# A change to a kernel

A Trainium2 kernel in raw Bass. Each change is traced through the code before it is run; then its result is given, and at the end why.

## The inputs

From the reference program:

~~~python
kernel_name = 'mk_seq_preln_d2_jaxref_r8_3d6d4e'
~~~

The reference program's inputs, by name, type and shape:

~~~text
L0_attn_x: float32 [1, 2048, 128]
L0_attn_w_qkv: float32 [384, 128]
L0_attn_w_proj: float32 [128, 128]
L0_attn_q_norm_w: float32 [8]
L0_attn_k_norm_w: float32 [8]
L0_ffn_w_freq_real: float32 [128, 128]
L0_ffn_w_freq_imag: float32 [128, 128]
L0_ffn_bias: float32 [128]
L1_attn_Wq: float32 [128, 128]
L1_attn_bq: float32 [128]
L1_attn_Wk: float32 [128, 128]
L1_attn_bk: float32 [128]
L1_attn_Wv: float32 [128, 128]
L1_attn_bv: float32 [128]
L1_attn_Wo: float32 [128, 128]
L1_attn_bo: float32 [128]
L1_attn_stdp: float32 [16]
L1_ffn_Wq: float32 [128, 2560]
L1_ffn_Wkv: float32 [128, 5120]
L1_ffn_Ws: float32 [128, 40]
L1_ffn_Wd: float32 [128, 40]
L1_ffn_Wo: float32 [64, 640]
~~~

## The kernel

This version passes the check below. Parts that the changes do not touch are left out, as marked.

~~~python
from contextlib import ExitStack
import numpy as np
import concourse.bass as bass
from concourse import mybir
F32 = mybir.dt.float32
F32R = mybir.dt.float32r
BF16 = mybir.dt.bfloat16
ALU = mybir.AluOpType
ACT = mybir.ActivationFunctionType
AX = mybir.AxisListType
P = 128
T = 2048
NT = T // P
D = 128
CH = 512
NC = T // CH
TPC = CH // P
H0, D0 = 16, 8
GH = 4
NG = H0 // GH
H1, E1, D1 = 8, 5, 64
TOP = 3
# ... lines 23 to 36 left out
def preparation0():
    out, late = [], None
    for g in range(NG):
        out += [(("stagek", g), 3), (("k", g, 0), 1), (("k", g, 1), 1)]
        if late:
            out.append((late, 1))
        out += [(("stageq", g), 3), (("q", g, 0), 1)]
        if g == 0:
            out += [(("rest", 0), 1), (("rest", 1), 1)]
        late = None
        for c in range(NC):
            if c + 1 < NC:
                out.append((("q", g, c + 1), 1))
            if c + 2 < NC:
                out.append((("k", g, c + 2), 1))
            items = []
            for i in range(TPC):
                for b in range(c + 1):
                    n = min(GH, TPC // (i + 1)) if b == c else 1
                    items += [(("max", g, c, i, b, h, n), 1) for h in range(0, GH, n)]
            if late:
                items.insert(5, (late, 1))
            out += items + [(("m", g, c), 0.5)]
            late = ("q2", g, c)
    return out + [(late, 1)]
def preparation1():
    out = []
    for h in range(H1):
        u = U1 * h
# ... lines 66 to 71 stand in the diff
            out += [(end + STAGE1[0], ("hi", h, c)), (end + STAGE1[1], ("lo", h, c))]
            out += [(end + STAGE1[2] + 0.3 * w, ("t", h, c, w)) for w in range(3)]
        for c in range(NC):
            end = u + M1 * c - MAX1
            start = end - M1 if c > 1 else u - MAX1 + 0.4 if c else u - U1 + PROJ1[1] + STAGE1[2] + 0.9
            items = [("max", h, TPC * c + i, b) for i in range(TPC) for b in range(NC)]
# ... lines 78 to 80 left out
def paced(preparation, units):
    places = {("q2", 0, c): MAX0[c] for c in range(NC)}
    places |= {("q2", g, NC - 1): units * g + MAX0[-1] for g in range(1, NG)}
    at, knots, costs = 0.0, [(0.0, -30.0)], []
    for step, cost in preparation:
        if step in places:
            knots.append((at, places[step]))
        costs.append(at)
        at += cost
    return [(float(np.interp(a, *zip(*knots))), step) for a, (step, _) in zip(costs, preparation)]
def merge(preparation, units, foreground):
    seq, i = [], 0
    for u in range(2 * units):
        while i < len(preparation) and preparation[i][0] < u / 2:
            seq.append(preparation[i][1])
            i += 1
        seq += foreground(u // 2, u % 2)
    assert i == len(preparation)
    return seq
class Ring:
    def __init__(self, seq, by_dve, by_act):
        self.turn, self.read, self.by_act, self.order = {}, {}, by_act, []
        counts = {True: 0, False: 0}
        for step in seq:
            if step[0] in by_dve + by_act:
                a = step[0] in by_act
                counts[a] += 1
                self.turn[step], self.read[step] = len(self.order), counts[a]
                self.order.append(step)
    def bank(self, step):
        return RING[self.turn[step] % len(RING)]
def build(nc, A):
    ctx = ExitStack()
    with ctx:
        def sem(name):
            return ctx.enter_context(nc.semaphore(name))
        def sbuf(stack, name, shape, dt=F32):
            return stack.enter_context(nc.sbuf_tensor(name, shape, dt))
        ps = ctx.enter_context(nc.psum_tensor("ps", [P, 8, CH], F32))
        x = sbuf(ctx, "x", [P, NT, D])
        ident = sbuf(ctx, "ident", [P, P])
        eps = sbuf(ctx, "eps", [P, 2])
        stats = sbuf(ctx, "stats", [P, NT, 6])
        meanvar = sbuf(ctx, "meanvar", [P, NT, 2])
# ... lines 125 to 130 stand in the diff
        masksb = s0("masksb", [P, 2, P], BF16)
        wqkv = s0("wqkv", [P, 3 * D])
        wproj = s0("wproj", [P, D])
        normw = s0("normw", [P, 2, D0])
# ... lines 135 to 160 stand in the diff
        rotating.close()
        kM1 = s0("kM1", [P, GH, T], F32R)
        kM = (kM0, kM1)
# ... lines 164 to 187 stand in the diff
        gate = s1("gate", [P, NT, 2, H1, E1])
        maskd = s1("maskd", [P, NT, H1, E1])
# ... lines 190 to 203 stand in the diff
        gt = s1("gt", [P, 2, 3, E1, D1])
        gs = s1("gs", [P, 3, 2, D1])
# ... lines 206 to 211 stand in the diff
        onm = s1("onm", [P, TPC, E1, D1])
        rd1 = s1("rd1", [P, TPC])
        mxp1 = s1("mxp1", [P, TPC, NC])
# ... lines 215 to 225 left out
        s_load1 = sem("s_load1")
# ... lines 227 to 233 left out
        s_mv = sem("s_mv")
        s_std = sem("s_std")
        s_xn = sem("s_xn")
        s_tp = sem("s_tp")
        s_xnT = sem("s_xnT")
# ... lines 239 to 245 left out
        s_stagev = sem("s_stagev")
        s_turn0 = sem("s_turn0")
        s_read0d = sem("s_read0d")
# ... lines 249 to 253 left out
        s_sc = sem("s_sc")
        s_exp = sem("s_exp")
        s_av = sem("s_av")
        s_oT = sem("s_oT")
        s_pj = sem("s_pj")
# ... lines 259 to 264 stand in the diff
        s_lq = sem("s_lq")
        s_g1 = sem("s_g1")
        s_g2 = sem("s_g2")
        s_gate = sem("s_gate")
        s_wh = sem("s_wh")
        s_gadd = sem("s_gadd")
# ... lines 271 to 279 left out
        s_oT1 = sem("s_oT1")
        s_z = sem("s_z")
# ... lines 282 to 288 stand in the diff
            seq = []
            k = u // 2 - 2
            if u % 2 == 0 and 0 <= k < N0 * NG:
# ... lines 292 to 298 left out
        def foreground1(u, half):
# ... lines 300 to 306 left out
            if 0 <= u - 4 < U1 * H1 and (u - 3) % M1 == 0:
                seq.append(("F", (u - 3) // M1 - 1))
            return seq
# ... lines 310 to 325 stand in the diff
            eng.wait_ge(a if step[0] in ring.by_act else d, ring.read[step])
        def wait_turn(eng, ring, step):
# ... lines 328 to 333 stand in the diff
            hh = slice(H0 * i + hs.start, H0 * i + hs.stop)
            a = qkv[:, :, 0:2 * D].rearrange("p n (h d) -> p n h d", d=D0)[:, :, hh, :]
# ... lines 336 to 338 left out
        def norm_and_rotate(eng, order_after, hs):
            half = D0 // 2
            parts = [heads(i, hs) for i in range(2)]
            for a, m, t, w, cos, sin in parts:
                ins = eng.tensor_tensor(a, a, m.unsqueeze(3).to_broadcast(list(a.shape)), ALU.mult)
            order_after(ins)
            for a, m, t, w, cos, sin in parts:
                ins = eng.tensor_tensor(a, a, w, ALU.mult)
            order_after(ins)
            for a, m, t, w, cos, sin in parts:
                eng.tensor_tensor(t[:, :, :, 0:half], a[:, :, :, 0:half], sin, ALU.mult)
                ins = eng.tensor_tensor(t[:, :, :, half:D0], a[:, :, :, half:D0], sin, ALU.mult)
# ... lines 351 to 355 left out
            for a, m, t, w, cos, sin in parts:
                eng.tensor_tensor(a[:, :, :, 0:half], a[:, :, :, 0:half], t[:, :, :, half:D0], ALU.subtract)
                ins = eng.tensor_tensor(a[:, :, :, half:D0], a[:, :, :, half:D0], t[:, :, :, 0:half], ALU.add)
# ... lines 359 to 361 left out
        def _(sp):
# ... lines 363 to 368 left out
            sp.dma_start(masks[:], A["masks"].rearrange("a p q -> p a q")).then_inc(s_load, 16)
            sp.dma_start(wproj[:], A["wprojT"]).then_inc(s_load, 16)
            sp.dma_start(dft[:], A["dft"].rearrange("a p q -> p a q")).then_inc(s_load, 16)
# ... lines 372 to 378 stand in the diff
                sp.dma_start(blin[:, i, :], A[name].partition_broadcast(P)).then_inc(s_load1, 16)
            sp.dma_start(bqcol[:], A["lbq"].rearrange("(p a) -> p a", a=1)).then_inc(s_load1, 16)
            sp.dma_start(stdp[:, 0, :], A["stdp"].partition_broadcast(P)).then_inc(s_load1, 16)
            sp.dma_start(blockm[:], A["blockm"]).then_inc(s_load1, 16)
            sp.dma_start(wgate[:, 0, :], A["Ws"]).then_inc(s_load1, 16)
            sp.dma_start(wgate[:, 1, :], A["Wd"]).then_inc(s_load1, 16)
            for i in range(3):
# ... lines 386 to 392 stand in the diff
                c0 = h * E1 * D1
                sp.dma_start(wraw[:, 0, :], A["Wq"][:, c0:c0 + E1 * D1]).then_inc(s_w, 16)
# ... lines 395 to 403 left out
        def _(pe):
            def transpose_tiles(src, ready, count):
                for c in range(NC):
                    pe.wait_ge(ready, count(c))
                    for i in range(TPC):
                        n = TPC * c + i
                        mm = pe.transpose(ps[:, c, P * i:P * (i + 1)], src[:, n, :], ident[:])
                    mm.then_inc(s_tp, 1)
# ... lines 412 to 429 left out
            def take(ring, step):
                turn = ring.turn[step]
                if turn >= len(RING):
                    wait_read(pe, ring, ring.order[turn - len(RING)])
                return ring.bank(step)
# ... lines 435 to 439 left out
            for step in SEQ0:
# ... lines 441 to 483 left out
                elif kind == "V":
# ... lines 485 to 491 left out
                    for h in range(GH):
                        u = 2 * k + h // 2
                        mm = pe.matmul(ps[32 * h:32 * h + 32, ACC, off:CH], stagev[:, g % 2, jt, h, :],
# ... lines 495 to 497 left out
                elif kind == "F":
                    _, g, c = step
                    m = g * NC + c
# ... lines 501 to 513 stand in the diff
                    wait_read(pe, ring0, ("at" if kind == "pj" else "lt", c))
                    for i in range(TPC):
                        n = TPC * c + i
# ... lines 517 to 572 stand in the diff
                    pe.matmul(o, xl[:, t], wh[:, j, :], start=False, stop=True).then_inc(s_turn1, 1)
                elif kind == "t":
# ... lines 575 to 578 left out
                elif kind == "max":
                    _, h, it, b = step
                    bank = take(ring1, step)
# ... lines 582 to 636 left out
                elif kind == "y":
                    n = step[1]
                    bank = take(ring1, step)
                    wait_read(pe, ring1, ("zt", n))
                    for i in range(3):
                        r = min(P, E1 * D1 - P * i)
                        mm = pe.matmul(ps[:, bank, 0:D], zT[0:r, n % 2, i, :], wout[0:r, i, :],
                                       start=i == 0, stop=i == 2)
                    mm.then_inc(s_turn1, 1)
# ... lines 646 to 660 stand in the diff
            act.wait_ge(s_ms, 1)
            nc.scalar.activation(msg[:, :, :, 0:GH], msg[:, :, :, 0:GH], ACT.Sqrt, bias=eps[:, 1:2],
                                 scale=1.0 / D0).then_inc(s_rms, 1)
            act.wait_ge(s_mixw, 1)
# ... lines 665 to 670 stand in the diff
                if kind in ("k", "q", "q2"):
                    _, g, c = step
                    wait_turn(act, ring0, step)
# ... lines 674 to 687 left out
                elif kind == "S":
# ... lines 689 to 694 left out
                    nc.scalar.activation(pbuf0[:, u % NP0, :, off:CH], ps[:, b:b + 2, off:CH], ACT.Exp,
                                         scale=float(D0) ** -0.5).then_inc(s_exp, 1)
                elif kind == "O":
# ... lines 698 to 702 left out
                    nc.scalar.activation(oT[:, m % 2, :], ps[:, ACC, :], ACT.Copy).then_inc(s_oT, 1)
                elif step == ("rest", 0):
# ... lines 705 to 742 stand in the diff
                                         h_qk[:, 1, tiles, :].unsqueeze(2).to_broadcast([P, TPC, 2, D1]), ACT.Copy)
                    nc.scalar.activation(sq1[:, :, 0:D1].bitcast(F32R), h_qk[:, 0, tiles, :],
# ... lines 745 to 786 left out
        def _(dve):
            v = nc.vector
            order = [0]
            def link(ins):
# ... lines 791 to 824 stand in the diff
            dve.wait_ge(s_qkvev, NT)
            def squares(hs):
                for i in range(2):
                    a, _, t, _, _, _ = heads(i, hs)
                    ins = v.tensor_tensor(t, a, a, ALU.mult)
# ... lines 830 to 842 left out
            for step in SEQ0:
# ... lines 844 to 888 left out
                elif kind == "F":
# ... lines 890 to 895 left out
                    dst = xn[:, TPC * c:TPC * (c + 1), 32 * g:32 * (g + 1)].rearrange("p n (h d) -> p n h d", d=D0)
                    v.tensor_tensor(dst, o[:, :, :, 0:D0], rden[:].unsqueeze(3).to_broadcast([P, TPC, GH, D0]),
                                    ALU.mult).then_inc(s_read0d, 1)
                elif kind in ("pj", "mix"):
                    c = step[1]
                    xc = x[:, TPC * c:TPC * (c + 1), :]
                    wait_turn(dve, ring0, step)
                    v.tensor_tensor(xc, ps[:, ring0.bank(step), :].rearrange("p (n d) -> p n d", n=TPC), xc,
                                    ALU.add).then_inc(s_read0d, 1)
                    wait_read(dve, ring0, step)
# ... lines 906 to 1009 stand in the diff
                        wait_turn(dve, ring1, ("proj", h - 1, NT - 1, 2))
                    link(v.tensor_copy(wh[:], wraw[:]))
                    v.tensor_tensor(wl[:], wraw[:], wh[:].bitcast(F32), ALU.subtract).then_inc(s_wh, 1)
                elif kind == "proj":
                    _, h, n, j = step
# ... lines 1015 to 1024 stand in the diff
                    dve.wait_ge(s_hi1, NC * h + c + 1)
                    v.tensor_tensor(sk2[:, :, 0:D1], h_qk[:, 1, tiles, :], sk1[:, :, 0:D1], ALU.subtract)
# ... lines 1027 to 1075 left out
        def _(pool):
            g_ = nc.gpsimd
            order = [0]
            def link(ins):
                order[0] += 1
                ins.then_inc(s_pool, 1)
                pool.wait_ge(s_pool, order[0])
# ... lines 1083 to 1090 left out
            for g in range(NG):
# ... lines 1092 to 1097 left out
                if g >= 2:
                    pool.wait_ge(s_av, N0 * (g - 1))
# ... lines 1100 to 1111 stand in the diff
                    if h >= 2 and n == 0:
                        pool.wait_ge(s_av1, U1 * (h - 1))
# ... lines 1114 to 1185 left out
~~~

## The check

Each version is built for the chip and then run in the instruction-level simulator with its race detector on. The run must end, and the outputs must be finite and agree with the reference within bounds. A version can fail by a data race, a semaphore race, a deadlock, NaN or inf, wrong values, a read of memory that it has not written, or a refusal by the build. The simulator fills memory that was never written with NaN and refuses most reads of bytes that still belong to an earlier tile.

## Change 1, to the kernel above

~~~diff
--- before.py
+++ after.py
@@ -66,6 +66,8 @@
         out.append((u - U1 - 4, ("w", h)))
         start, step = u - U1 + PROJ1[0], (PROJ1[1] - PROJ1[0]) / NT
         for n in range(NT):
+            if h == 0 and n % TPC == 0:
+                out.append((start + step * n, ("gates", n // TPC)))
             out += [(start + step * (n + j / 3), ("proj", h, n, j)) for j in range(3)]
         for c in range(NC):
             end = start + step * TPC * (c + 1)
@@ -125,6 +127,16 @@
         std = sbuf(ctx, "std", [P, NT])
         rstd = sbuf(ctx, "rstd", [P, NT])
         oT = sbuf(ctx, "oT", [P, 2, CH])
+        fold = sbuf(ctx, "fold", [P, D1])
+        ones = sbuf(ctx, "ones", [P, 1])
+        wgate = sbuf(ctx, "wgate", [P, 2, H1 * E1])
+        wout = sbuf(ctx, "wout", [P, 3, D])
+        wlin = sbuf(ctx, "wlin", [P, 4, D])
+        blin = sbuf(ctx, "blin", [P, 3, D])
+        bqcol = sbuf(ctx, "bqcol", [P, 1])
+        stdp = sbuf(ctx, "stdp", [P, 3, H0])
+        blockm = sbuf(ctx, "blockm", [P, D])
+        bd = sbuf(ctx, "bd", [P, 3, D])
         l0 = ExitStack()
         s0 = lambda name, shape, dt=F32: sbuf(l0, name, shape, dt)
         identb = s0("identb", [P, P], BF16)
@@ -135,26 +147,35 @@
         rope = s0("rope", [P, NT, 2, D0 // 2])
         mix = s0("mix", [P, P])
         bias0 = s0("bias0", [P, D])
-        xn = s0("xn", [P, NT, D])
-        xnT = s0("xnT", [P, T])
-        qkv = s0("qkv", [P, NT, 3 * D])
         ms = s0("ms", [P, NT, 2 * H0])
+        mxp = s0("mxp", [P, TPC, GH, NC])
+        mx = s0("mx", [P, TPC, GH])
+        rden = s0("rden", [P, TPC, GH])
         stageq = s0("stageq", [P, NT, GH, 32])
         stagek = s0("stagek", [P, NT, GH, 32])
         stagev = s0("stagev", [P, 2, NT, GH, 32])
         qT = s0("qT", [P, 2, T], F32R)
-        mxp = s0("mxp", [P, TPC, GH, NC])
-        mx = s0("mx", [P, TPC, GH])
-        rden = s0("rden", [P, TPC, GH])
-        rotating = ExitStack()
-        sp_ = lambda name, shape, dt=F32: sbuf(rotating, name, shape, dt)
-        masks = sp_("masks", [P, 2, P])
-        dft = sp_("dft", [P, 2, P])
-        ndft = sp_("ndft", [P, P])
-        wfreq = sp_("wfreq", [P, 2, P])
-        ab = sp_("ab", [P, 2, P])
-        rotating.close()
+        early = ExitStack()
+        se = lambda name, shape, dt=F32: sbuf(early, name, shape, dt)
+        masks = se("masks", [P, 2, P])
+        dft = se("dft", [P, 2, P])
+        ndft = se("ndft", [P, P])
+        wfreq = se("wfreq", [P, 2, P])
+        ab = se("ab", [P, 2, P])
+        early.close()
         pbuf0 = s0("pbuf0", [P, NP0, 2, CH])
+        xn = s0("xn", [P, NT, D])
+        xnT = s0("xnT", [P, T])
+        linear = ExitStack()
+        lt = sbuf(linear, "lt", [P, 2, 2, CH])
+        aT = sbuf(linear, "aT", [P, T])
+        linear.close()
+        qkv = s0("qkv", [P, NT, 3 * D])
+        linear = ExitStack()
+        qfT = sbuf(linear, "qfT", [P, T])
+        kf = sbuf(linear, "kf", [P, NT, D])
+        vf = sbuf(linear, "vf", [P, NT, D + 2])
+        linear.close()
         kM0 = s0("kM0", [P, GH, T], F32R)
         rotating = ExitStack()
         tmp = sbuf(rotating, "tmp", [P, NT, 2 * H0, D0])
@@ -164,24 +185,6 @@
         l0.close()
         l1 = ExitStack()
         s1 = lambda name, shape, dt=F32: sbuf(l1, name, shape, dt)
-        fold = s1("fold", [P, D1])
-        ones = s1("ones", [P, 1])
-        wgate = s1("wgate", [P, 2, H1 * E1])
-        wout = s1("wout", [P, 3, D])
-        lin = ExitStack()
-        sl = lambda name, shape, dt=F32: sbuf(lin, name, shape, dt)
-        wlin = sl("wlin", [P, 4, D])
-        blin = sl("blin", [P, 3, D])
-        bqcol = sl("bqcol", [P, 1])
-        stdp = sl("stdp", [P, 3, H0])
-        blockm = sl("blockm", [P, D])
-        bd = sl("bd", [P, 3, D])
-        qfT = sl("qfT", [P, T])
-        lt = sl("lt", [P, 2, 2, CH])
-        kf = sl("kf", [P, NT, D])
-        vf = sl("vf", [P, NT, D + 2])
-        aT = sl("aT", [P, T])
-        lin.close()
         z = s1("z", [P, NT, E1, D1])
         xh = s1("xh", [P, T], F32R)
         xl = s1("xl", [P, T], F32R)
@@ -190,14 +193,6 @@
         wraw = s1("wraw", [P, 3, E1 * D1])
         wh = s1("wh", [P, 3, E1 * D1], F32R)
         wl = s1("wl", [P, 3, E1 * D1], F32R)
-        ranking = ExitStack()
-        sr = lambda name, shape, dt=F32: sbuf(ranking, name, shape, dt)
-        y_n = sr("y_n", [P, NT, D])
-        y_nT = sr("y_nT", [P, T])
-        beats = sr("beats", [P, 2, 2 * NT * H1, E1 - 1])
-        sig = sr("sig", [P, NT, 2, H1, E1])
-        rank = sr("rank", [P, NT, 2, H1, E1])
-        ranking.close()
         final = ExitStack()
         zT = sbuf(final, "zT", [P, 2, 3, P])
         final.close()
@@ -206,6 +201,12 @@
         gsum = s1("gsum", [P, 3, D1])
         h_qk = s1("h_qk", [P, 2, NT, D1])
         h_v = s1("h_v", [P, 2, NT, D1])
+        ranking = ExitStack()
+        sr = lambda name, shape, dt=F32: sbuf(ranking, name, shape, dt)
+        beats = sr("beats", [P, 2, 2 * TPC * H1, E1 - 1])
+        sig = sr("sig", [P, NT, 2, H1, E1])
+        rank = sr("rank", [P, NT, 2, H1, E1])
+        ranking.close()
         pbuf1 = s1("pbuf1", [P, NP1, 2, CH])
         den = s1("den", [P, 2, 2, CH])
         on = s1("on", [P, TPC, D1])
@@ -259,6 +260,8 @@
         s_res = sem("s_res")
         s_mixw = sem("s_mixw")
         s_mixc = sem("s_mixc")
+        s_gaddv = sem("s_gaddv")
+        s_xl = sem("s_xl")
         s_lin = sem("s_lin")
         s_lind = sem("s_lind")
         s_lina = sem("s_lina")
@@ -282,7 +285,6 @@
         STEPS0 = [(c, jt) for c in range(NC) for jt in range(TPC * (c + 1))]
         N0 = len(STEPS0)
         LAST0 = [TPC * (c + 1) * (c + 2) // 2 for c in range(NC)]
-        LN_LIN, LN_FFN1 = 1, 2
         def foreground0(u, half):
             if half == 0:
                 return [("S", u)] if u < 2 * N0 * NG else []
@@ -310,16 +312,25 @@
         after0 = []
         for c in range(NC):
             u = 2 * (N0 * (NG - 1) + LAST0[c] + 3) + 1
-            for i, kind in enumerate(("at", "pj", "sd", "ln", "lt", "mix")):
+            for i, kind in enumerate(("at", "pj", "sd", "ln", "lt", "mix", "sd2", "ln2", "lt2")):
                 after0.append((u + 1.8 + 1.6 * i, (kind, c)))
+            u += 1.8 + 1.6 * 9
+            i = 3 * c
+            for a, step in enumerate((("lin", i), ("lin", i + 1), ("ex", i), ("el", i), ("lin", i + 2), ("ex", i + 1),
+                                      ("el", i + 1), ("ex", i + 2), ("el", i + 2))):
+                after0.append((u + 0.8 * a, step))
         after1 = []
         for n in range(NT):
             u = U1 * (H1 - 1) + M1 * (n // TPC + 1) + 3
             after1 += [(u + 3 + n % TPC, ("zt", n)), (u + 4.5 + n % TPC, ("y", n))]
         by_place = lambda steps: sorted(steps, key=lambda p: p[0])
-        SEQ0 = merge(by_place(paced(preparation0(), 2 * N0) + after0), 2 * N0 * NG + 24, foreground0)
+        SEQ0 = merge(by_place(paced(preparation0(), 2 * N0) + after0), 2 * N0 * NG + 36, foreground0)
+        NORM = {step: i for i, step in enumerate(
+            [s for s in SEQ0 if s[0] in ("sd", "sd2")] + [("sd3", c) for c in range(NC)])}
+        assert [s for s in SEQ0 if s[0] in ("pj", "mix")] == [
+            ({"sd": "pj", "sd2": "mix"}[s[0]], s[1]) for s in NORM if s[0] != "sd3"]
         SEQ1 = merge(by_place(preparation1() + after1), U1 * H1 + 16, foreground1)
-        ring0 = Ring(SEQ0, ("max", "F", "pj", "mix"), ("k", "q", "q2", "at", "lt"))
+        ring0 = Ring(SEQ0, ("max", "F", "pj", "mix", "lin"), ("k", "q", "q2", "at", "lt", "lt2"))
         ring1 = Ring(SEQ1, ("proj", "max", "F", "y"), ("t", "q2", "zt"))
         def wait_read(eng, ring, step):
             a, d = (s_read0a, s_read0d) if ring is ring0 else (s_read1a, s_read1d)
@@ -328,6 +339,11 @@
             eng.wait_ge(s_turn0 if ring is ring0 else s_turn1, ring.turn[step] + 1)
         def diag(c, jt):
             return max(0, P * (jt - TPC * c))
+        def wait_experts(eng, m):
+            if m < NT and m % 2:
+                eng.wait_ge(s_gaddv, (m + 1) // 2)
+            else:
+                eng.wait_ge(s_gadd, m // 2 + 1 if m < NT else m - NT // 2 + 1)
         first, rest = slice(0, GH), slice(GH, H0)
         def heads(i, hs):
             n = hs.stop - hs.start
@@ -372,7 +388,6 @@
             sp.dma_start(wfreq[:, 0, :], A["wre"]).then_inc(s_load, 16)
             sp.dma_start(wfreq[:, 1, :], A["wim"]).then_inc(s_load, 16)
             sp.dma_start(bias0[:], A["bias0"].partition_broadcast(P)).then_inc(s_load, 16)
-            sp.wait_ge(s_res, NC)
             for i, name in enumerate(["lWq", "lWk", "lWv", "lWo"]):
                 sp.dma_start(wlin[:, i, :], A[name]).then_inc(s_load1, 16)
             for i, name in enumerate(["lbk", "lbv", "lbo"]):
@@ -386,7 +401,7 @@
                 r = min(P, E1 * D1 - P * i)
                 sp.dma_start(wout[0:r, i, :], A["Wo"][P * i:P * i + r, :]).then_inc(s_load1, 16)
             sp.dma_start(fold[:], A["fold"]).then_inc(s_load1, 16)
-            sp.wait_ge(s_res, 2 * NC)
+            sp.wait_ge(s_res, NC)
             for h in range(H1):
                 if h:
                     sp.wait_ge(s_wh, h)
@@ -501,13 +516,27 @@
                     pe.wait_ge(s_oT, m + 1)
                     chunk_transposes(ring0, step,
                                      lambda i: oT[:, m % 2, P * i:P * (i + 1)]).then_inc(s_turn0, 1)
-                elif kind in ("at", "lt"):
+                elif kind in ("at", "lt", "lt2"):
                     c = step[1]
                     if kind == "at":
                         wait_read(pe, ring0, ("F", NG - 1, c))
                     else:
-                        pe.wait_ge(s_xn, NC + c + 1)
+                        pe.wait_ge(s_xn, NC + NORM["sd" if kind == "lt" else "sd2", c] + 1)
                     chunk_transposes(ring0, step, lambda i: xn[:, TPC * c + i, :]).then_inc(s_turn0, 1)
+                elif kind == "lin":
+                    i = step[1]
+                    b = take(ring0, step)
+                    wait_read(pe, ring0, ("lt2", i // 3))
+                    pe.wait_ge(s_load1, 16 * 16)
+                    if i % 3 == 0:
+                        mm = pe.matmul(ps[:, b, :], wlin[:, 0, :], xnT[:, CH * (i // 3):CH * (i // 3 + 1)],
+                                       start=True, stop=True)
+                    else:
+                        for a in range(2):
+                            n = TPC * (i // 3) + 2 * (i % 3 - 1) + a
+                            mm = pe.matmul(ps[:, b, 2 * D * a:2 * D * (a + 1)], xnT[:, P * n:P * (n + 1)],
+                                           wlin[:, 1:3, :].rearrange("p a d -> p (a d)"), start=True, stop=True)
+                    mm.then_inc(s_turn0, 1)
                 elif kind in ("pj", "mix"):
                     c = step[1]
                     b = take(ring0, step)
@@ -517,56 +546,58 @@
                         mm = pe.matmul(ps[:, b, P * i:P * (i + 1)], xnT[:, P * n:P * (n + 1)],
                                        (wproj if kind == "pj" else mix)[:], start=True, stop=True)
                     mm.then_inc(s_turn0, 1)
-            wait_read(pe, ring0, ("mix", NC - 1))
-            pe.wait_ge(s_load1, 16 * 16)
-            transpose_tiles(y_n, s_xn, lambda c: NC * (LN_LIN + 1) + c + 1)
-            for c in range(NC):
-                pe.wait_ge(s_xnT, NC * LN_LIN + c + 1)
-                pe.matmul(ps[:, 4 + c, :], wlin[:, 0, :], y_nT[:, CH * c:CH * (c + 1)],
-                          start=True, stop=True).then_inc(s_lin, 1)
-            for m in range(NT // 2):
-                b = m % 4
-                if m >= 4:
-                    pe.wait_ge(s_lq, NC + m - 3)
-                for i in range(2):
-                    n = 2 * m + i
-                    mm = pe.matmul(ps[:, b, 2 * D * i:2 * D * (i + 1)], y_nT[:, P * n:P * (n + 1)],
-                                   wlin[:, 1:3, :].rearrange("p a d -> p (a d)"), start=True, stop=True)
-                mm.then_inc(s_lin, 1)
-            pe.wait_ge(s_lind, NC + NT // 2)
+            items = 3 * NC
+            pe.wait_ge(s_lind, items)
             for n in range(NT):
                 mm = pe.matmul(ps[:, 4, 0:D + 2], kf[:, n, :], vf[:, n, :], start=n == 0, stop=n == NT - 1)
             mm.then_inc(s_lin, 1)
-            pe.wait_ge(s_lind, NC + NT // 2 + 1)
-            for c in range(NC):
+            pe.wait_ge(s_lind, items + 1)
+            def numerators(c):
                 b = 2 * (c % 2)
                 if c >= 2:
-                    pe.wait_ge(s_lind, NC + NT // 2 + c)
+                    pe.wait_ge(s_lind, items + c)
                 pe.matmul(ps[:, b, :], bd[:, 0, :], qfT[:, CH * c:CH * (c + 1)], start=True, stop=True)
                 pe.matmul(ps[:, b + 1, :], bd[:, 1, :], qfT[:, CH * c:CH * (c + 1)],
                           start=True, stop=True).then_inc(s_lin, 1)
-            for c in range(NC):
-                pe.wait_ge(s_lind, NC + NT // 2 + 2 + c)
+            def output(c):
+                pe.wait_ge(s_lind, items + 2 + c)
                 for i in range(TPC):
                     n = TPC * c + i
                     mm = pe.matmul(ps[:, 4 + c, P * i:P * (i + 1)], aT[:, P * n:P * (n + 1)], wlin[:, 3, :],
                                    start=True, stop=True)
                 mm.then_inc(s_pj, 1)
-            transpose_tiles(y_n, s_xn, lambda c: NC * (LN_FFN1 + 1) + c + 1)
-            for n in range(NT):
-                pe.wait_ge(s_xnT, NC * LN_FFN1 + n // TPC + 1)
-                b, i = 4 + n // 6, n % 6
-                mm = pe.matmul(ps[:, b, 80 * i:80 * (i + 1)], y_nT[:, P * n:P * (n + 1)],
-                               wgate[:, :, :].rearrange("p a f -> p (a f)"), start=True, stop=True)
-                if i == 5 or n == NT - 1:
-                    mm.then_inc(s_g1, 1)
-            pe.wait_ge(s_g2, 3)
+            def transposes3(c):
+                pe.wait_ge(s_xn, NC + NORM["sd3", c] + 1)
+                for i in range(TPC):
+                    mm = pe.transpose(ps[:, c, P * i:P * (i + 1)], xn[:, TPC * c + i, :], ident[:])
+                mm.then_inc(s_tp, 1)
+            def logits(c):
+                pe.wait_ge(s_xnT, NC + c + 1)
+                for i in range(TPC):
+                    n = TPC * c + i
+                    mm = pe.matmul(ps[:, 4 + c, 80 * i:80 * (i + 1)], xnT[:, P * n:P * (n + 1)],
+                                   wgate[:, :, :].rearrange("p a f -> p (a f)"), start=True, stop=True)
+                mm.then_inc(s_g1, 1)
+            for c in range(NC + 1):
+                if c < NC:
+                    numerators(c)
+                if c:
+                    output(c - 1)
+                if c >= 3:
+                    transposes3(c - 3)
+            transposes3(2)
+            logits(0)
+            transposes3(3)
+            for c in range(1, NC):
+                logits(c)
+            pe.wait_ge(s_g2, NC)
             for step in SEQ1:
                 kind = step[0]
                 if kind == "proj":
                     _, h, n, j = step
                     bank = take(ring1, step)
                     pe.wait_ge(s_wh, h + 1)
+                    pe.wait_ge(s_xl, n // TPC + 1)
                     o, t = ps[:, bank, 0:E1 * D1], slice(P * n, P * (n + 1))
                     pe.matmul(o, xh[:, t], wh[:, j, :], start=True, stop=False)
                     pe.matmul(o, xh[:, t], wl[:, j, :], start=False, stop=False)
@@ -646,15 +677,13 @@
         @block.scalar
         def _(act):
             msg = ms[:].rearrange("p n (a h) -> p n a h", a=2)
-            def norm_std(k):
-                act.wait_ge(s_mv, k + 1 + (NC if k else 0))
-                nc.scalar.activation(std[:], meanvar[:, :, 1], ACT.Sqrt, bias=eps[:, 0:1]).then_inc(s_std, 1)
-            def copy_chunks(dst, k):
-                for c in range(NC):
-                    act.wait_ge(s_tp, NC * k + c + 1)
-                    nc.scalar.activation(dst[:, CH * c:CH * (c + 1)], ps[:, c, :], ACT.Copy).then_inc(s_xnT, 1)
-            norm_std(0)
-            copy_chunks(xnT, 0)
+            def deviation(tiles, count):
+                act.wait_ge(s_mv, count)
+                nc.scalar.activation(std[:, tiles], meanvar[:, tiles, 1], ACT.Sqrt, bias=eps[:, 0:1]).then_inc(s_std, 1)
+            deviation(slice(0, NT), 1)
+            for c in range(NC):
+                act.wait_ge(s_tp, c + 1)
+                nc.scalar.activation(xnT[:, CH * c:CH * (c + 1)], ps[:, c, :], ACT.Copy).then_inc(s_xnT, 1)
             for n in range(NT):
                 act.wait_ge(s_qkv, n + 1)
                 nc.scalar.activation(qkv[:, n, :], ps[:, 4 + n % 4, 0:3 * D], ACT.Copy).then_inc(s_qkvev, 1)
@@ -665,6 +694,8 @@
             nc.scalar.activation(ab[:], ps[:, 0:2, 0:P], ACT.Copy).then_inc(s_mixc, 1)
             act.wait_ge(s_mixw, 2)
             nc.scalar.activation(mix[:], ps[:, 2, 0:P], ACT.Copy, scale=1.0 / D).then_inc(s_mixc, 1)
+            act.wait_ge(s_load1, 16 * 16)
+            nc.scalar.activation(stdp[:, 1, :], stdp[:, 0, :], ACT.Exp, scale=-1.0).then_inc(s_lina, 1)
             act.wait_ge(s_pconst, 1)
             for step in SEQ0:
                 kind = step[0]
@@ -705,38 +736,44 @@
                     act.wait_ge(s_ms, 2)
                     nc.scalar.activation(msg[:, :, :, GH:], msg[:, :, :, GH:], ACT.Sqrt, bias=eps[:, 1:2],
                                          scale=1.0 / D0).then_inc(s_rms, 1)
-                elif kind in ("at", "lt"):
+                elif kind in ("at", "lt", "lt2"):
                     c = step[1]
                     wait_turn(act, ring0, step)
                     nc.scalar.activation(xnT[:, CH * c:CH * (c + 1)], ps[:, ring0.bank(step), :],
                                          ACT.Copy).then_inc(s_read0a, 1)
-                elif kind == "sd":
-                    c = step[1]
-                    tiles = slice(TPC * c, TPC * (c + 1))
-                    act.wait_ge(s_mv, 1 + c + 1)
-                    nc.scalar.activation(std[:, tiles], meanvar[:, tiles, 1], ACT.Sqrt,
-                                         bias=eps[:, 0:1]).then_inc(s_std, 1)
-            norm_std(LN_LIN)
-            copy_chunks(y_nT, LN_LIN)
-            act.wait_ge(s_load1, 16 * 16)
-            nc.scalar.activation(stdp[:, 1, :], stdp[:, 0, :], ACT.Exp, scale=-1.0).then_inc(s_lina, 1)
-            for m in range(NC + NT // 2):
-                act.wait_ge(s_lq, m + 1)
-                w = CH if m < NC else 2 * D
-                nc.scalar.activation(lt[:, m % 2, 0, 0:w], lt[:, m % 2, 0, 0:w], ACT.Exp).then_inc(s_lina, 1)
-            norm_std(LN_FFN1)
-            copy_chunks(y_nT, LN_FFN1)
-            for b in range(3):
-                act.wait_ge(s_g1, b + 1)
-                w = min(6, NT - 6 * b)
-                nc.scalar.activation(sig[:, 6 * b:6 * b + w, :, :, :].rearrange("p n a h e -> p (n a h e)"),
-                                     ps[:, 4 + b, 0:80 * w], ACT.Exp, scale=-1.0).then_inc(s_g2, 1)
+                elif kind in ("sd", "sd2"):
+                    deviation(slice(TPC * step[1], TPC * (step[1] + 1)), 2 + NORM[step])
+                elif kind == "ex":
+                    i = step[1]
+                    if i % 3 == 0:
+                        wait_read(act, ring0, ("lin", i))
+                    else:
+                        act.wait_ge(s_lq, i - i // 3)
+                    w = 2 * D if i % 3 else CH
+                    nc.scalar.activation(lt[:, i % 2, 0, 0:w], lt[:, i % 2, 0, 0:w], ACT.Exp).then_inc(s_lina, 1)
+            def tokens(c):
+                act.wait_ge(s_tp, NC + c + 1)
+                q = slice(CH * c, CH * (c + 1))
+                nc.scalar.activation(xh[:, q], ps[:, c, :], ACT.Copy)
+                nc.scalar.activation(xnT[:, q], ps[:, c, :], ACT.Copy).then_inc(s_xnT, 1)
+            for c in range(NC):
+                deviation(slice(TPC * c, TPC * (c + 1)), 2 + NORM["sd3", c])
+                if c >= 2:
+                    tokens(c - 2)
+            tokens(2)
+            tokens(3)
+            for c in range(NC):
+                act.wait_ge(s_g1, c + 1)
+                nc.scalar.activation(sig[:, TPC * c:TPC * (c + 1), :, :, :].rearrange("p n a h e -> p (n a h e)"),
+                                     ps[:, 4 + c, 0:80 * TPC], ACT.Exp, scale=-1.0).then_inc(s_g2, 1)
             for step in SEQ1:
                 kind = step[0]
                 if kind == "hi":
                     _, h, c = step
                     tiles = slice(TPC * c, TPC * (c + 1))
-                    act.wait_ge(s_gadd, NT * h + TPC * (c + 1))
+                    wait_experts(act, NT * h + TPC * (c + 1) - 1)
+                    if h == 0:
+                        wait_experts(act, TPC * (c + 1) - 2)
                     if h or c:
                         wait_turn(act, ring1, ("t", h, c - 1, 2) if c else ("t", h - 1, NC - 1, 2))
                     nc.scalar.activation(sk1[:].rearrange("p n (a d) -> p n a d", a=2).bitcast(F32R),
@@ -791,34 +828,27 @@
                 order[0] += 1
                 ins.then_inc(s_dve, 1)
                 dve.wait_ge(s_dve, order[0])
-            def norm(k, dst):
-                for n in range(NT):
+            def statistics(first, count):
+                for n in range(first, first + count):
                     ins = v.bn_stats(stats[:, n, :], x[:, n, :])
                 link(ins)
-                for n in range(NT):
+                for n in range(first, first + count):
                     ins = v.bn_aggr(meanvar[:, n, :], stats[:, n, :])
                 ins.then_inc(s_mv, 1)
-                dve.wait_ge(s_std, k + 1 + (NC if k else 0))
-                link(v.reciprocal(rstd[:], std[:]))
-                for n in range(NT):
-                    ins = v.tensor_scalar(dst[:, n, :], x[:, n, :], meanvar[:, n, 0:1], rstd[:, n:n + 1],
+            def norm(first, count, done):
+                dve.wait_ge(s_std, done)
+                link(v.reciprocal(rstd[:, first:first + count], std[:, first:first + count]))
+                for n in range(first, first + count):
+                    ins = v.tensor_scalar(xn[:, n, :], x[:, n, :], meanvar[:, n, 0:1], rstd[:, n:n + 1],
                                           ALU.subtract, ALU.mult)
                     if n % TPC == TPC - 1:
                         ins.then_inc(s_xn, 1)
-            def residual(bank, k, bias=None):
-                for c in range(NC):
-                    dve.wait_ge(s_pj, c + 1)
-                    xc = x[:, TPC * c:TPC * (c + 1), :]
-                    ins = v.tensor_tensor(xc, ps[:, bank + c, :].rearrange("p (n d) -> p n d", n=TPC), xc, ALU.add)
-                    if bias is not None:
-                        link(ins)
-                        ins = v.tensor_tensor(xc, xc, bias.unsqueeze(1).to_broadcast([P, TPC, D]), ALU.add)
-                    ins.then_inc(s_res, 1)
-                dve.wait_ge(s_res, NC * (k + 1))
             v.memset(eps[:, 0:1], LN_EPS)
             v.memset(eps[:, 1:2], RMS_EPS)
+            v.memset(ones[:], 1.0)
             dve.wait_ge(s_load, 16 * 12)
-            norm(0, xn)
+            statistics(0, NT)
+            norm(0, NT, 1)
             v.tensor_copy(identb[:], ident[:])
             v.tensor_copy(masksb[:], masks[:])
             v.tensor_scalar(ndft[:], dft[:, 1, :], -1.0, None, ALU.mult).then_inc(s_const, 1)
@@ -906,104 +936,110 @@
                     if kind == "mix":
                         v.tensor_tensor(xc, xc, bias0[:].unsqueeze(1).to_broadcast([P, TPC, D]),
                                         ALU.add).then_inc(s_res, 1)
+                        dve.wait_ge(s_res, c + 1)
+                    statistics(TPC * c, TPC)
+                elif kind in ("ln", "ln2"):
+                    c = step[1]
+                    wait_read(dve, ring0, ("at" if kind == "ln" else "lt", c))
+                    norm(TPC * c, TPC, 2 + NORM["sd" + kind[2:], c])
+                elif kind == "lin":
+                    i = step[1]
+                    wait_turn(dve, ring0, step)
+                    if i == 0:
+                        dve.wait_ge(s_stagev, NG)
+                        dve.wait_ge(s_sc, 2 * N0 * (NG - 1))
+                        dve.wait_ge(s_load1, 16 * 16)
+                        v.memset(vf[:, :, D:D + 1], 1.0)
+                        v.memset(vf[:, :, D + 1:D + 2], 0.0)
+                    if i >= 2:
+                        dve.wait_ge(s_lind, i - 1)
+                    b = ring0.bank(step)
+                    if i % 3 == 0:
+                        v.tensor_scalar(lt[:, i % 2, 0, :], ps[:, b, :], bqcol[:, 0:1], 0.0, ALU.add, ALU.min)
+                        v.tensor_scalar(lt[:, i % 2, 1, :], ps[:, b, :], bqcol[:, 0:1], 0.0, ALU.add,
+                                        ALU.max).then_inc(s_read0d, 1)
                         continue
-                    for n in range(TPC * c, TPC * (c + 1)):
-                        ins = v.bn_stats(stats[:, n, :], x[:, n, :])
-                    link(ins)
-                    for n in range(TPC * c, TPC * (c + 1)):
-                        ins = v.bn_aggr(meanvar[:, n, :], stats[:, n, :])
-                    ins.then_inc(s_mv, 1)
-                elif kind == "ln":
-                    c = step[1]
-                    tiles = slice(TPC * c, TPC * (c + 1))
-                    dve.wait_ge(s_std, 1 + c + 1)
-                    wait_read(dve, ring0, ("at", c))
-                    link(v.reciprocal(rstd[:, tiles], std[:, tiles]))
-                    for n in range(TPC * c, TPC * (c + 1)):
-                        ins = v.tensor_scalar(xn[:, n, :], x[:, n, :], meanvar[:, n, 0:1], rstd[:, n:n + 1],
-                                              ALU.subtract, ALU.mult)
-                    ins.then_inc(s_xn, 1)
-            dve.wait_ge(s_res, NC)
-            norm(LN_LIN, y_n)
-            v.memset(vf[:, :, D:D + 1], 1.0)
-            v.memset(vf[:, :, D + 1:D + 2], 0.0)
-            v.memset(ones[:], 1.0)
-            dve.wait_ge(s_lina, 1)
+                    n = TPC * (i // 3) + 2 * (i % 3 - 1)
+                    kv = ps[:, b, :].rearrange("p (n a d) -> p n a d", n=2, a=2)
+                    z0, z1 = (lt[:, i % 2, a, 0:2 * D].rearrange("p (n d) -> p n d", n=2) for a in range(2))
+                    bk, bv = (blin[:, a, :].unsqueeze(1).to_broadcast([P, 2, D]) for a in range(2))
+                    v.tensor_tensor(z1, kv[:, :, 0, :], bk, ALU.add)
+                    v.tensor_tensor(vf[:, n:n + 2, 0:D], kv[:, :, 1, :], bv, ALU.add).then_inc(s_read0d, 1)
+                    wait_read(dve, ring0, step)
+                    link(v.tensor_scalar(z0, z1, 0.0, None, ALU.min))
+                    v.tensor_scalar(z1, z1, 0.0, None, ALU.max).then_inc(s_lq, 1)
+                elif kind == "el":
+                    i = step[1]
+                    dve.wait_ge(s_lina, i + 2)
+                    if i % 3 == 0:
+                        wait_read(dve, ring0, ("lin", i))
+                        c = i // 3
+                        out, z0, z1 = qfT[:, CH * c:CH * (c + 1)], lt[:, i % 2, 0, :], lt[:, i % 2, 1, :]
+                    else:
+                        dve.wait_ge(s_lq, i - i // 3)
+                        n = TPC * (i // 3) + 2 * (i % 3 - 1)
+                        out = kf[:, n:n + 2, :]
+                        z0, z1 = (lt[:, i % 2, a, 0:2 * D].rearrange("p (n d) -> p n d", n=2) for a in range(2))
+                    v.tensor_tensor(out, z0, z1, ALU.add).then_inc(s_lind, 1)
             link(v.tensor_scalar(stdp[:, 1, :], stdp[:, 1, :], 1.0, None, ALU.add))
             link(v.reciprocal(stdp[:, 2, :], stdp[:, 1, :]))
             link(v.tensor_tensor(bd[:, 2, :].rearrange("p (h d) -> p h d", d=D0),
                                  blockm[:].rearrange("p (h d) -> p h d", d=D0),
                                  stdp[:, 2, :].unsqueeze(2).to_broadcast([P, H0, D0]), ALU.mult))
-            def split_sign(m):
-                dve.wait_ge(s_lin, m + 1)
-                if m >= 2:
-                    dve.wait_ge(s_lind, m - 1)
-                if m < NC:
-                    z0, z1 = lt[:, m % 2, 0, :], lt[:, m % 2, 1, :]
-                    v.tensor_scalar(z0, ps[:, 4 + m, :], bqcol[:, 0:1], 0.0, ALU.add, ALU.min)
-                    v.tensor_scalar(z1, ps[:, 4 + m, :], bqcol[:, 0:1], 0.0, ALU.add, ALU.max).then_inc(s_lq, 1)
-                    return
-                j = m - NC
-                kv = ps[:, j % 4, :].rearrange("p (n a d) -> p n a d", n=2, a=2)
-                z0, z1 = (lt[:, m % 2, i, 0:2 * D].rearrange("p (n d) -> p n d", n=2) for i in range(2))
-                bk, bv = (blin[:, i, :].unsqueeze(1).to_broadcast([P, 2, D]) for i in range(2))
-                link(v.tensor_tensor(z1, kv[:, :, 0, :], bk, ALU.add))
-                v.tensor_tensor(vf[:, 2 * j:2 * j + 2, 0:D], kv[:, :, 1, :], bv, ALU.add)
-                link(v.tensor_scalar(z0, z1, 0.0, None, ALU.min))
-                v.tensor_scalar(z1, z1, 0.0, None, ALU.max).then_inc(s_lq, 1)
-            def elu1(m):
-                dve.wait_ge(s_lina, m + 2)
-                dve.wait_ge(s_lq, m + 1)
-                if m < NC:
-                    out, z0, z1 = qfT[:, CH * m:CH * (m + 1)], lt[:, m % 2, 0, :], lt[:, m % 2, 1, :]
-                else:
-                    out = kf[:, 2 * (m - NC):2 * (m - NC) + 2, :]
-                    z0, z1 = (lt[:, m % 2, i, 0:2 * D].rearrange("p (n d) -> p n d", n=2) for i in range(2))
-                v.tensor_tensor(out, z0, z1, ALU.add).then_inc(s_lind, 1)
-            items = NC + NT // 2
-            for m in range(items + 1):
-                if m < items:
-                    split_sign(m)
-                if m:
-                    elu1(m - 1)
-            dve.wait_ge(s_lin, items + 1)
+            items = 3 * NC
+            dve.wait_ge(s_lin, 1)
             v.tensor_tensor(bd[:, 0, :], ps[:, 4, 0:D], bd[:, 2, :], ALU.mult)
             v.tensor_scalar(bd[:, 1, :], blockm[:], ps[:, 4, D:D + 1], None, ALU.mult).then_inc(s_lind, 1)
             dve.wait_ge(s_lind, items + 1)
-            for c in range(NC):
-                dve.wait_ge(s_lin, items + 2 + c)
+            def quotients(c):
+                dve.wait_ge(s_lin, 2 + c)
                 b = 2 * (c % 2)
                 z0, z1 = lt[:, c % 2, 0, :], lt[:, c % 2, 1, :]
                 link(v.tensor_scalar(z0, ps[:, b + 1, :], 1e-6, None, ALU.add))
                 link(v.reciprocal(z1, z0))
                 v.tensor_tensor(aT[:, CH * c:CH * (c + 1)], ps[:, b, :], z1, ALU.mult).then_inc(s_lind, 1)
-            residual(4, 1, blin[:, 2, :])
-            norm(LN_FFN1, y_n)
-            dve.wait_ge(s_xnT, NC * (LN_FFN1 + 1))
-            link(v.tensor_copy(xh[:], y_nT[:]))
-            link(v.tensor_tensor(xl[:], y_nT[:], xh[:].bitcast(F32), ALU.subtract))
-            dve.wait_ge(s_g2, 3)
-            link(v.tensor_scalar(sig[:], sig[:], 1.0, None, ALU.add))
-            link(v.reciprocal(sig[:], sig[:]))
-            sg = sig[:].rearrange("p n a h e -> p (n a h) e")
-            rk = rank[:].rearrange("p n a h e -> p (n a h) e")
-            link(v.memset(rank[:], 0.0))
-            for r in range(1, E1):
-                lo, hi = slice(0, E1 - r), slice(r, E1)
-                v.tensor_tensor(beats[:, 0, :, 0:E1 - r], sg[:, :, hi], sg[:, :, lo], ALU.is_gt)
-                link(v.tensor_tensor(beats[:, 1, :, 0:E1 - r], sg[:, :, lo], sg[:, :, hi], ALU.is_ge))
-                link(v.tensor_tensor(rk[:, :, lo], rk[:, :, lo], beats[:, 0, :, 0:E1 - r], ALU.add))
-                link(v.tensor_tensor(rk[:, :, hi], rk[:, :, hi], beats[:, 1, :, 0:E1 - r], ALU.add))
-            link(v.tensor_scalar(rank[:], rank[:], TOP - 0.5, None, ALU.is_lt))
-            v.tensor_copy(maskd[:], rank[:, :, 1, :, :])
-            for i, a in enumerate((1, 0)):
-                ins = v.tensor_tensor(gate[:, :, i, :, :], sig[:, :, a, :, :], rank[:, :, a, :, :], ALU.mult)
-            link(ins)
+            def residual(c):
+                dve.wait_ge(s_pj, c + 1)
+                xc = x[:, TPC * c:TPC * (c + 1), :]
+                link(v.tensor_tensor(xc, ps[:, 4 + c, :].rearrange("p (n d) -> p n d", n=TPC), xc, ALU.add))
+                link(v.tensor_tensor(xc, xc, blin[:, 2, :].unsqueeze(1).to_broadcast([P, TPC, D]), ALU.add))
+                statistics(TPC * c, TPC)
+            for c in range(NC + 1):
+                if c < NC:
+                    quotients(c)
+                if c:
+                    residual(c - 1)
+                if c >= 2:
+                    norm(TPC * (c - 2), TPC, 2 + NORM["sd3", c - 2])
+            norm(TPC * (NC - 1), TPC, 2 + NORM["sd3", NC - 1])
+            dve.wait_ge(s_g2, NC)
             v.memset(sq2[:], 0.0)
             link(v.memset(k2T[D1:D1 + 1, :, :].bitcast(F32), 1.0))
+            def gates(c):
+                tiles = slice(TPC * c, TPC * (c + 1))
+                sc, rc = sig[:, tiles], rank[:, tiles]
+                link(v.tensor_scalar(sc, sc, 1.0, None, ALU.add))
+                link(v.reciprocal(sc, sc))
+                sg = sc.rearrange("p n a h e -> p (n a h) e")
+                rk = rc.rearrange("p n a h e -> p (n a h) e")
+                link(v.memset(rc, 0.0))
+                for r in range(1, E1):
+                    lo, hi = slice(0, E1 - r), slice(r, E1)
+                    v.tensor_tensor(beats[:, 0, :, 0:E1 - r], sg[:, :, hi], sg[:, :, lo], ALU.is_gt)
+                    link(v.tensor_tensor(beats[:, 1, :, 0:E1 - r], sg[:, :, lo], sg[:, :, hi], ALU.is_ge))
+                    link(v.tensor_tensor(rk[:, :, lo], rk[:, :, lo], beats[:, 0, :, 0:E1 - r], ALU.add))
+                    link(v.tensor_tensor(rk[:, :, hi], rk[:, :, hi], beats[:, 1, :, 0:E1 - r], ALU.add))
+                link(v.tensor_scalar(rc, rc, TOP - 0.5, None, ALU.is_lt))
+                v.tensor_copy(maskd[:, tiles], rank[:, tiles, 1, :, :])
+                for i, a in enumerate((1, 0)):
+                    ins = v.tensor_tensor(gate[:, tiles, i, :, :], sig[:, tiles, a, :, :], rank[:, tiles, a, :, :],
+                                          ALU.mult)
+                link(ins)
             for step in SEQ1:
                 kind = step[0]
-                if kind == "w":
+                if kind == "gates":
+                    gates(step[1])
+                elif kind == "w":
                     h = step[1]
                     dve.wait_ge(s_w, 48 * (h + 1))
                     if h:
@@ -1015,10 +1051,15 @@
                     m = NT * h + n
                     wait_turn(dve, ring1, step)
                     if m >= 2:
-                        dve.wait_ge(s_gadd, m - 1)
+                        wait_experts(dve, m - 2)
                     v.tensor_tensor(gt[:, m % 2, j], ps[:, ring1.bank(step), 0:E1 * D1].rearrange(
                         "p (e d) -> p e d", e=E1), gate[:, n, min(j, 1), h, :].unsqueeze(2).to_broadcast([P, E1, D1]),
                         ALU.mult).then_inc(s_read1d, 1)
+                    if m < NT and m % 2 and j == 2:
+                        wait_read(dve, ring1, step)
+                        g = gt[:, m % 2].rearrange("p j e d -> p j d e")
+                        v.tensor_reduce(h_qk[:, :, n, :], g[:, 0:2], AX.X, ALU.add)
+                        v.tensor_reduce(h_v[:, 0, n, :], g[:, 2], AX.X, ALU.add).then_inc(s_gaddv, 1)
                 elif kind == "lo":
                     _, h, c = step
                     tiles = slice(TPC * c, TPC * (c + 1))
@@ -1100,12 +1141,19 @@
                 gv = qkv[:, :, 2 * D + 32 * g:2 * D + 32 * (g + 1)].rearrange("p n (h d) -> p n h d", d=D0)
                 g_.tensor_copy(stagev[:, g % 2, :, :, 0:D0], gv).then_inc(s_stagev, 1)
                 pool.wait_ge(s_stagev, g + 1)
-            pool.wait_ge(s_g1, 3)
+            for c in range(NC):
+                pool.wait_ge(s_xnT, NC + c + 1)
+                q = slice(CH * c, CH * (c + 1))
+                g_.tensor_tensor(xl[:, q], xnT[:, q], xh[:, q].bitcast(F32), ALU.subtract).then_inc(s_xl, 1)
+            pool.wait_ge(s_xl, NC)
+            pool.wait_ge(s_g2, NC)
             link(g_.memset(z[:], 0.0))
             for step in SEQ1:
                 if step[0] == "proj" and step[3] == 2:
                     _, h, n, _j = step
                     m = NT * h + n
+                    if m < NT and m % 2:
+                        continue
                     wait_read(pool, ring1, step)
                     if h and n == 0:
                         pool.wait_ge(s_st1, NC * h)
~~~

### Trace

**Step 1. The hunks in order.**
- `preparation1`: four `("gates", c)` steps ahead of head 0's `proj` steps of chunk c.
- `ctx`: `fold` to `bd` become permanent, about 7.9 KB per partition.
- `l0`: `xn`, `xnT`, `qkv` move behind `pbuf0`; `lt`, `aT` lie on `qkv`; `qfT`, `kf`, `vf` lie on `kM0`.
- `l1`: the linear buffers, `y_n` and `y_nT` go; `beats`, `sig`, `rank` move behind `h_v`, onto `pbuf1`.
- Semaphores `s_gaddv`, `s_xl`; `SEQ0` gains `sd2/ln2/lt2/lin/ex/el`; `NORM`; `lin` and `lt2` join ring0; `wait_experts`.
- SP: the first `s_res` wait goes, the second falls to `NC`.
- PE: `lin`, then the tail `numerators`, `output`, `transposes3`, `logits` on banks 0–7; `proj` waits `s_xl`.
- ACT: `deviation`, `ex`, `tokens`, four `sig` writes. DVE: `lin`, `el`, `quotients`, `residual`, `gates`, odd-tile reductions. Pool: `xl` from `xnT`; odd tiles of head 0 skipped.

**Step 2. Do the norm counts agree?** `LAST0` is 4, 12, 24, 40, so chunks start 16, 24 and 32 places apart. `sd2` lies 6.4 after `sd`, which gives the order sd0, sd2_0, sd1 and so on: `NORM` 0 to 7, with sd3 at 8 to 11. `s_mv` is 1 after the first norm; sd0 waits `2 + 0`, the value that `statistics` after pj0 gives. `s_std` runs alike. `s_xn` is 4 at first, and lt0 waits `NC + 0 + 1` = 5, produced by ln0. The last, sd3 of chunk 3, waits 4+11+1 = 16; twelve further chunk norms give 16. The counts agree.

**Step 3. The linear items.** `s_lq` rises only for items with i%3 != 0: i=1 waits 1, i=2 waits 2, i=4 waits 3, i=11 waits 8, the total. `s_lina` is 1 from `stdp`, so `el` i waits i+2. Could `lt[:, i % 2]` be overwritten early? `dve.wait_ge(s_lind, i - 1)` means `el` i−2 has finished. `s_load1` counts 4+3+1+1+1+2+3+1 = 16 loads, which matches `16 * 16`.

**Step 4. Overlays of the linear part.** `lt` plus `aT` is 16384 of the 24576 bytes of `qkv`; `dve.wait_ge(s_stagev, NG)` covers Pool's reads, and the q/k staging precedes group 3's transposes and scores. `qfT`+`kf`+`vf` is 24704 of 32768 bytes on `kM0`. Its last group is 2, on the reading that groups alternate in `kM`; `s_sc >= 240` covers the scores of groups 0 to 2.

**Step 5. Tail banks and waits.** `transposes3(0)` writes bank 0, last used by `numerators(2)`. It waits for norm 0, which DVE issues after `quotients(2)` has read the bank. Chunk 1 follows `quotients(3)` in the same way, as do chunks 2 and 3. `logits(c)` writes bank 4+c after `residual(c)`. Is there a cycle? `deviation(2)` needs `output(2)`, which PE issues ahead of `transposes3(0)`; `output(3)` needs `quotients(3)`, ahead of norm 1 on DVE. The chain runs through.

**Step 6. Expert counts.** m=0 waits `s_gadd` 1, m=1 waits `s_gaddv` 1, m=15 waits 8, m=16 waits `s_gadd` 9. Pool gives 8 in head 0 and then one per tile. `hi` waits both parities in head 0. DVE's reduction follows `wait_read` of its j=2 step, and the earlier two writes are older on DVE's FIFO.

**Step 7. Offsets within `l0`, in bytes.** Small tensors through `rden` end at 6848, `stageq` 15040, `stagek` 23232, `stagev` 39616, `qT` 56000. `pbuf0` takes 4096·NP0; then `xn` 8192 and `xnT` 8192. In `l1`: `z` 20480, `xh` 28672, `xl` 36864, `gate` 41984, `maskd` 44544, `wraw` 48384, `wh` 52224, `wl` 56064, `gt` 63744, `gs` 65280, `gsum` 66048, `h_qk` 74240, `h_v` 82432, `beats` 84480, `sig` 89600, `rank` 94720.

**Step 8. Early use of `l1`.** `wraw` (44544–48384) lies in `qT` and is loaded at `sp.wait_ge(s_res, NC)`. The last mix follows every score matmul, so `qT` is dead by then. `xh` and `xl` lie on staging areas, dead as well.

**Step 9. Does the ranking area meet live `xnT`?** NP0 is in a left-out line. Since `V` for pair k comes at unit 2k+4, about 4 to 6 slots are plausible. With 6, `xnT` is 88768–96960: `rank` lies wholly inside it, and so do the last 832 bytes of `sig`. With 5, `xnT` is 84672–92864; with 4, 80576–88768. Both meet `sig`.

**Step 10. Who still reads `xnT` then?** PE's `logits`, and Pool: `g_.tensor_tensor(xl[:, q], xnT[:, q], xh[:, q]...)`, which increments `s_xl`. ACT's `sig` writes wait only `act.wait_ge(s_g1, c + 1)`. With NP0=6, chunk 3 of `sig` (88320–89600) covers the first 832 bytes of `xnT`; `s_g1 >= 4` clears PE's reads, but no wait carries Pool's.

DVE: `dve.wait_ge(s_g2, NC)`, then `gates(0)` does `v.memset(rc, 0.0)` on 89600–90880, bytes 832–2112 of `xnT`. `s_g2` comes from ACT, ACT's from PE, and neither has waited on `s_xl`. The `w` step waits on `s_w`. PE's first `s_xl` wait is in `proj`, whose DVE reads come after `gates(0)`. So Pool's reads of chunks 0 and 1 and these writes have no order.

With NP0 4 or 5 the `sig` write of chunk 0, after only `s_g1 >= 1`, also reaches columns that later `logits` read: for 4, 84480–85760 is `xnT` chunks 1 and 2; for 5, it is chunk 0, left unordered with Pool.

**Step 11. Other slot counts.** With NP0=7 the overlap is `rank` 92864–94720, chunk 0 only, first touched by `gates(2)`. By then DVE has read proj results that PE made after `s_xl >= 1`, so that case is ordered. Space there: about 21.4 KB of `ctx` plus 84672+8192+8192+24576+65536 = 191168, near 212.6 KB against about 212,800 bytes; eight slots would not fit that figure.

**Step 12. Weighing.** Counters, rings and the linear overlays hold. The uncovered access is Pool's `xnT` read against `sig` and `rank` laid over the moved `xnT`; the semaphore `s_xl` exists, but neither ACT nor DVE waits on it before those writes. For four to six slots the edge is missing on every schedule, so a data race should be reported. The unseen NP0 is the main doubt: seven would allow a pass, eight a refusal for space.

Verdict before the run: it fails with a data race (chance of passing: 27 in 100).

### Result

The version failed with a data race.

~~~text
RaceCondition: Single-core race (core 0)
WRITE(sig) without proper synchronization with prior op READ(xnT) which is Pool instruction #33, but this WRITE is only synchronized with Pool instructions through #32.
Prior Instruction I-22491 :  PL TensorTensor wait:S[s_xnT]>=5 out=[dt.float32r@xl_set:[[2048, 128], [1, 512]]] in=[dt.float32@xnT_set:[[2048, 128], [1, 512]], dt.float32@xh_set:[[2048, 128], [1, 512]]] op=AluOpType.subtract  update:S[s_xl]++1
Current Instruction I-15033 : ACT Activation wait:S[s_g1]>=4 out=[dt.float32@sig_set+960:[[1280, 128], [1, 320]]] in=[dt.float32@ps_set+3584:[[4096, 128], [1, 320]], 0, -1, 0] func=ActivationFunctionType.Exp  update:S[s_g2]++1
~~~

## Trying a fix

Step 10 found this fault. The unordered write is ACT's `sig` chunk 3 (`sig_set+960`, `S[s_g1]>=4`); the prior read is Pool's `xnT` chunk 0 (`S[s_xnT]>=5`). ACT must wait for all four `s_xl` counts; `s_g2` then carries them to DVE's `rank` writes.

~~~diff
--- before.py
+++ after.py
@@ -763,4 +763,5 @@
             tokens(2)
             tokens(3)
+            act.wait_ge(s_xl, NC)
             for c in range(NC):
                 act.wait_ge(s_g1, c + 1)
~~~

Pool's four subtractions need only `s_xnT` counts that ACT gives in `tokens`, ahead of the new wait, so no cycle arises. `NC` equals the total of `s_xl`, and no space changes. DVE's `gates` start after `s_g2` reaches `NC`, so `rank` over `xnT` is ordered too. The doubt that remains is a later fault in head 0: left-out users of `s_gadd`, or `pbuf1` over the ranking buffers. Chance of passing: 83 in 100.

The patched version passed the check.

The run confirms that the wait closes the reported race; the patched version was not run on a chip. It cures the fault. The try's "must wait for all four" is too strong: with six slots `rank` ends at 94720, before `xnT` chunk 3 at 94912, so three counts are enough. The patch gives up the overlap of ACT's first `sig` writes with Pool's subtractions. The doubts about left-out users of `s_gadd` and about `pbuf1` did not show.

## Why change 1 failed

The deciding rule is in the Trainium skill's architecture page: engines run in parallel and are ordered only by semaphores, and unsynchronised access to one memory is a real hazard. In the kernel before the change `y_nT` and `sig` were separate, and DVE did the subtraction itself.

On a chip. Part of `xl` could be computed from the exponentials that ACT writes to `sig` if Pool ran late (not run).

The trace in hindsight. Step 10 decided it, on the offsets of step 7, which recount correctly.

Step 10 has one slip: "With NP0 4 or 5" the chunk 0 write "also reaches columns that later `logits` read". For 5 it covers 84672–85760 of `xnT`, inside chunk 0, which `logits(0)` has already read when `s_g1` is 1.

Step 9's slot count was a guess; the message fits six, which sets aside step 11's seven and eight. Step 4's alternation of `kM` rests on a reading of unseen lines.

The second conflict named, DVE's `v.memset(rc, 0.0)` on `xnT`, is ordered in the patched version, since `s_g2` there follows ACT's `s_xl` wait.

To carry over. When a change moves buffers so that a new tile overlays an older one and also gives another engine a read of the older tile, compute the byte ranges and check that every write of the new tile that touches bytes of such a read is ordered after that read, directly or through a chain of waits, with a count that covers it.
